# The GpSimd result-scatter loop of the expert phase and its scratch storage

A Trainium2 kernel in raw Bass, reviewed for correctness before it was run.

## The reference

~~~python
import numpy as np
import jax
import jax.numpy as jnp
def _softmax(x, axis=-1):
    return jax.nn.softmax(x, axis=axis)
def _gelu(x):
    return jax.nn.gelu(x, approximate=True)
def _silu(x):
    return jax.nn.silu(x)
def _sigmoid(x):
    return jax.nn.sigmoid(x)
def _layernorm(x, axis=-1, eps=1e-05):
    m = jnp.mean(x, axis=axis, keepdims=True)
    v = jnp.var(x, axis=axis, keepdims=True)
    return (x - m) / jnp.sqrt(v + eps)
def _scatter_add(tgt, idx, src, axis=0):
    return tgt.at[idx].add(src)
def _segment_sum(src, seg, n):
    return jax.ops.segment_sum(src, seg, n)
kernel_name = 'mk_seq_preln_d1_jaxref_r8_80a1b8'
def setup_inputs(seed: int=0):
    np.random.seed(seed)
    _w = jnp.asarray
    def _L0_attn_setup():
        import jax, jax.numpy as jnp
        import numpy as np
        HEAD_NUM = 16
        key = jax.random.key(seed)
        ks = jax.random.split(key, 9)
        B, S, D = (4, 256, 128)
        def xavier(k, shape):
            limit = jnp.sqrt(6.0 / (shape[0] + shape[1]))
            return jax.random.uniform(k, shape, jnp.float32, -limit, limit)
        return {'x': jax.random.normal(ks[0], (B, S, D), jnp.float32), 'Wq': xavier(ks[1], (D, D)), 'bq': jnp.zeros((D,), jnp.float32), 'Wk': xavier(ks[2], (D, D)), 'bk': jnp.zeros((D,), jnp.float32), 'Wv': xavier(ks[3], (D, D)), 'bv': jnp.zeros((D,), jnp.float32), 'Wo': xavier(ks[4], (D, D)), 'bo': jnp.zeros((D,), jnp.float32)}
    _L0_attn_in = _L0_attn_setup()
    def _L0_ffn_setup():
        import jax, jax.numpy as jnp
        import numpy as np
        B, S, D, F, E = (2, 256, 128, 512, 8)
        LN_EPS = 1e-05
        def _layer_norm(x, gamma, beta):
            mu = jnp.mean(x, axis=-1, keepdims=True)
            var = jnp.mean(jnp.square(x - mu), axis=-1, keepdims=True)
            return (x - mu) * jax.lax.rsqrt(var + LN_EPS) * gamma + beta
        key = jax.random.key(seed)
        ks = jax.random.split(key, 8)
        def xavier(k, shape):
            fan_in, fan_out = (shape[-1], shape[-2])
            a = jnp.sqrt(6.0 / (fan_in + fan_out))
            return jax.random.uniform(k, shape, jnp.float32, -a, a)
        return {'tgt': jax.random.normal(ks[0], (B, S, D), jnp.float32), 'Wr': xavier(ks[1], (E, D)), 'br': jnp.zeros((E,), jnp.float32), 'W1': xavier(ks[2], (E, F, D)), 'b1': jnp.zeros((E, F), jnp.float32), 'W2': xavier(ks[3], (E, D, F)), 'b2': jnp.zeros((E, D), jnp.float32), 'gamma': jnp.ones((D,), jnp.float32), 'beta': jnp.zeros((D,), jnp.float32)}
    _L0_ffn_in = _L0_ffn_setup()
    _d = {'L0_attn_x': _L0_attn_in['x'], 'L0_attn_Wq': _L0_attn_in['Wq'], 'L0_attn_bq': _L0_attn_in['bq'], 'L0_attn_Wk': _L0_attn_in['Wk'], 'L0_attn_bk': _L0_attn_in['bk'], 'L0_attn_Wv': _L0_attn_in['Wv'], 'L0_attn_bv': _L0_attn_in['bv'], 'L0_attn_Wo': _L0_attn_in['Wo'], 'L0_attn_bo': _L0_attn_in['bo'], 'L0_ffn_Wr': _L0_ffn_in['Wr'], 'L0_ffn_br': _L0_ffn_in['br'], 'L0_ffn_W1': _L0_ffn_in['W1'], 'L0_ffn_b1': _L0_ffn_in['b1'], 'L0_ffn_W2': _L0_ffn_in['W2'], 'L0_ffn_b2': _L0_ffn_in['b2'], 'L0_ffn_gamma': _L0_ffn_in['gamma'], 'L0_ffn_beta': _L0_ffn_in['beta']}
    _x0 = _d['L0_attn_x']
    _d['L0_attn_x'] = jax.random.normal(jax.random.fold_in(jax.random.key(seed), 1), (8, 512, 128), dtype=_x0.dtype)
    del _x0
    return _d
def reference(L0_attn_x, L0_attn_Wq, L0_attn_bq, L0_attn_Wk, L0_attn_bk, L0_attn_Wv, L0_attn_bv, L0_attn_Wo, L0_attn_bo, L0_ffn_Wr, L0_ffn_br, L0_ffn_W1, L0_ffn_b1, L0_ffn_W2, L0_ffn_b2, L0_ffn_gamma, L0_ffn_beta):
    def _L0_attn_ref(x, Wq, bq, Wk, bk, Wv, bv, Wo, bo):
        import jax, jax.numpy as jnp
        import numpy as np
        HEAD_NUM = 16
        B, S, D = x.shape
        H = HEAD_NUM
        hd = D // H
        def proj(W, b):
            return (x @ W.T + b).reshape(B, S, H, hd).transpose(0, 2, 1, 3)
        Q, K, V = (proj(Wq, bq), proj(Wk, bk), proj(Wv, bv))
        scale = 1.0 / jnp.sqrt(jnp.float32(hd))
        scores = jnp.einsum('bhqd,bhkd->bhqk', Q, K) * scale
        attn = jax.nn.softmax(scores, axis=-1)
        out = jnp.einsum('bhqk,bhkd->bhqd', attn, V)
        out = out.transpose(0, 2, 1, 3).reshape(B, S, D)
        return out @ Wo.T + bo
    def _L0_ffn_ref(tgt, Wr, br, W1, b1, W2, b2, gamma, beta):
        import jax, jax.numpy as jnp
        import numpy as np
        B, S, D, F, E = (2, 256, 128, 512, 8)
        LN_EPS = 1e-05
        def _layer_norm(x, gamma, beta):
            mu = jnp.mean(x, axis=-1, keepdims=True)
            var = jnp.mean(jnp.square(x - mu), axis=-1, keepdims=True)
            return (x - mu) * jax.lax.rsqrt(var + LN_EPS) * gamma + beta
        logits = jnp.einsum('bsd,ed->bse', tgt, Wr) + br
        top_v, top_i = jax.lax.top_k(logits, 2)
        top_w = jax.nn.softmax(top_v, axis=-1)
        n_exp = logits.shape[-1]
        router_w = jnp.sum(jax.nn.one_hot(top_i, n_exp, dtype=top_w.dtype) * top_w[..., None], axis=-2)
        h = jnp.einsum('bsd,efd->bsef', tgt, W1) + b1
        h = jax.nn.relu(h)
        o = jnp.einsum('bsef,edf->bsed', h, W2) + b2
        tgt2 = jnp.einsum('bsed,bse->bsd', o, router_w)
        return _layer_norm(tgt + tgt2, gamma, beta)
    x = L0_attn_x
    x = x + _L0_attn_ref(_layernorm(x, axis=-1), L0_attn_Wq, L0_attn_bq, L0_attn_Wk, L0_attn_bk, L0_attn_Wv, L0_attn_bv, L0_attn_Wo, L0_attn_bo)
    x = x + _L0_ffn_ref(_layernorm(x, axis=-1), L0_ffn_Wr, L0_ffn_br, L0_ffn_W1, L0_ffn_b1, L0_ffn_W2, L0_ffn_b2, L0_ffn_gamma, L0_ffn_beta)
    return x
_drawn_inputs = setup_inputs
def setup_inputs(seed=0):
    import zlib
    import numpy as np
    out = dict(_drawn_inputs(seed))
    spreads = {'L0_attn_bq': (0.0, 0.478),
     'L0_attn_bk': (0.0, 0.8),
     'L0_attn_bv': (0.0, 0.1),
     'L0_attn_bo': (0.0, 0.1),
     'L0_ffn_br': (0.0, 0.1),
     'L0_ffn_b1': (0.0, 0.1),
     'L0_ffn_b2': (0.0, 0.1),
     'L0_ffn_gamma': (1.0, 0.2),
     'L0_ffn_beta': (0.0, 0.1)}
    factors = {}
    for name, (base, spread) in spreads.items():
        noise = np.random.default_rng([zlib.crc32(name.encode()), seed]).standard_normal(out[name].shape)
        drawn = base * np.exp(spread * noise) if base else spread * noise
        out[name] = jnp.asarray(drawn.astype(out[name].dtype))
    for name, factor in factors.items():
        out[name] = (out[name] * factor).astype(out[name].dtype)
    return out
~~~

## The kernel before

This version passed the check below.

Parts that the change does not touch are left out, as marked.

~~~python
from contextlib import ExitStack
import numpy as np
import concourse.bass as bass
from concourse import mybir
ALU = mybir.AluOpType
ACT = mybir.ActivationFunctionType
F32 = mybir.dt.float32
F32R = mybir.dt.float32r
U32 = mybir.dt.uint32
I32 = mybir.dt.int32
AX_X = mybir.AxisListType.X
ds = bass.ds
P = 128
B, S, D = 8, 512, 128
H = 16
HD = D // H
TILES = S // P
QUADS = H // 4
GROUPS = QUADS * TILES
E = 8
F = 512
FC = F // P
N = B * S
HALVES = 2
SLOTS = HALVES * P
REGION = N + SLOTS
GOALS = 4
TAILS = E // HALVES
ROW = D + 4
NOWHERE = 1 << 20
SCALE = float(np.float32(1.0) / np.sqrt(np.float32(HD)))
EPS = 1e-5
SCORE_ROWS = 3 * HD
SHIFT_ROW = SCORE_ROWS
ST_LAG = 5
PV_LAG = 7
FIRST_BEAT = -11
LAST_BEAT = GROUPS * (B - 1) + 46
LOOP_FROM = 37
LOOPS = 5
SIDES = 14
HIGHS = 10
PLACE_STEPS = 1 + TILES + 5
S_BANKS = 3
ST_BANKS = 2
PT_SLOTS = 4
# ... lines 47 to 72 left out
SIDE = {}
# ... lines 74 to 117 left out
def layer(nc, x, Wq, bq, Wk, bk, Wv, bv, Wo, bo, Wr, br, W1, b1, W2, b2, gamma, beta, out):
    sent = nc.dram_tensor("sent", (E * REGION, ROW), F32, kind="Internal").ap()
    results = nc.dram_tensor("results", (2 * N, D), F32, kind="Internal").ap()
    unread = nc.dram_tensor("unread", (HALVES, TILES), F32, kind="Internal").ap()
    with ExitStack() as ctx:
        def sb(name, shape, dt=F32):
            return ctx.enter_context(nc.sbuf_tensor(name, shape, dt))
# ... lines 125 to 146 left out
def attention(nc, x, Wq, bq, Wk, bk, Wv, bv, Wo, bo, Wr, br, W1, b1, W2, beta, kept, sent):
    xres, ident, fill = kept.xres, kept.ident, kept.fill
    with ExitStack() as ctx:
        def sb(name, shape, dt=F32):
            return ctx.enter_context(nc.sbuf_tensor(name, shape, dt))
        def sem(name):
            return ctx.enter_context(nc.semaphore(name))
        def psum(name, banks=1):
            return ctx.enter_context(nc.psum_tensor(name, [P, banks, 512], F32))
# ... lines 156 to 173 left out
        eps = sb("eps", [P, TILES])
        zero4, minus_mean, shift = sb("zero4", [P, TILES]), sb("minus_mean", [P, TILES]), sb("shift", [P, TILES])
        minus_mean2, shift2 = sb("minus_mean2", [P, TILES]), sb("shift2", [P, TILES])
        wraw = kept.xn2[:, 0:4, :]
# ... lines 178 to 224 left out
        tokens_i = sb("tokens_i", [P, E], I32)
        tail = sb("tail", [P, HALVES, ROW])
        s_psum = psum("s_psum", S_BANKS)
        st_psum = psum("st_psum", ST_BANKS)
# ... lines 229 to 300 left out
        def _(pool):
            def first_norm(t):
                b = t.every(GROUPS, -10, B)
                t.wait(pool, moments_done, b + 1, 1)
                nc.gpsimd.tensor_tensor(vareps[:], moments[:, :, 1], eps[:], ALU.add).then_inc(vareps_done, 1)
                t.wait(pool, vareps_done, b + 1, 1)
                if b > 0:
                    t.wait(pool, xn_done, b, 1)
                nc.gpsimd.tensor_tensor(minus_mean[:], zero4[:], moments[:, :, 0], ALU.subtract)
                nc.gpsimd.tensor_tensor(rstd[:], vareps[:], power[:], ALU.pow).then_inc(rstd_done, 1)
                t.wait(pool, rstd_done, b + 1, 1)
# ... lines 312 to 316 left out
            nc.gpsimd.memset(power[:], -0.5).then_inc(pool_consts, 1)
            nc.gpsimd.memset(zero4[:], 0.0).then_inc(pool_consts, 1)
            nc.gpsimd.memset(eps[:], EPS).then_inc(pool_consts, 1)
            pool.wait_ge(pool_consts, 3)
# ... lines 321 to 344 left out
            def places(t, b):
# ... lines 346 to 351 left out
                t.wait(pool, counts_read, b + 1, 1)
                step(start[:, 0, :], fill[:], zero_e[:], ALU.add)
                for j in range(TILES):
                    step(start[:, j + 1, :] if j < TILES - 1 else fill[:], start[:, j, :], counts[:, 1, j, :], ALU.add)
                step(place[:], start[:], counts[:, 0], ALU.add)
                step(picked[:], hot[:], place[:].unsqueeze(2).to_broadcast([P, TILES, 2, E]), ALU.mult)
                for half in (4, 2):
                    step(picked[:, :, :, 0:half], picked[:, :, :, 0:half], picked[:, :, :, half:2 * half], ALU.add)
                step(placef[:], picked[:, :, :, 0], picked[:, :, :, 1], ALU.add)
                assert steps[0] == PLACE_STEPS
            def beat(t):
                if t.every(GROUPS, -10, B) is not None and t.T > -10:
                    first_norm(t)
                if (b := t.every(GROUPS, -8, B)) is not None:
# ... lines 366 to 369 left out
                    nc.gpsimd.tensor_tensor(xres[:, at, :], xres[:, at, :],
                                            bob[:].unsqueeze(1).to_broadcast([P, TILES, D]), ALU.add)\
                        .then_inc(xbo_done, 1)
                if (b := t.every(GROUPS, 35, B)) is not None:
                    t.wait(pool, moments2_done, b + 1, 1)
                    nc.gpsimd.tensor_tensor(vareps2[:], moments2[:, :, 1], eps[:], ALU.add).then_inc(vareps2_done, 1)
                    t.wait(pool, vareps2_done, b + 1, 1)
                    nc.gpsimd.tensor_tensor(minus_mean2[:], zero4[:], moments2[:, :, 0], ALU.subtract)
                    nc.gpsimd.tensor_tensor(rstd2[:], vareps2[:], power[:], ALU.pow).then_inc(rstd2_done, 1)
                    t.wait(pool, rstd2_done, b + 1, 1)
                    nc.gpsimd.tensor_tensor(shift2[:], minus_mean2[:], rstd2[:], ALU.mult).then_inc(shift2_done, 1)
                if (b := t.every(GROUPS, 37, B)) is not None:
                    t.wait(pool, xn2_done, b + 1, 1)
                    nc.gpsimd.tensor_tensor(goal[:], goal[:], step[:], ALU.add).then_inc(goal_next, 1)
                    t.wait(pool, goal_next, b + 1, 1)
                    nc.gpsimd.tensor_tensor(xrow[:, :, :, D].bitcast(U32), goal[:], zero[:], ALU.add)\
                        .then_inc(goal_set, 1)
                    at = t.tiles(b)
                    if b == 0:
                        pool.wait_ge(later_loaded, 16)
                    nc.gpsimd.tensor_tensor(xres[:, at, :], xres[:, at, :], kept.beta[:].unsqueeze(1)
                                            .to_broadcast([P, TILES, D]), ALU.add)
                if (b := t.every(GROUPS, 44, B)) is not None:
                    places(t, b)
                if (b := t.every(GROUPS, 46, B)) is not None:
                    t.wait(pool, placeu_done, b + 1, 1)
                    t.wait(pool, goal_set, b + 1, 1)
                    t.wait(pool, xn2_kept, b + 1, 1)
                    nc.gpsimd.tensor_tensor(fence[:], zero[:], zero[:], ALU.add)
                    for k in range(2):
                        for j in range(TILES):
# ... lines 401 to 498 left out
        def _(dve):
# ... lines 500 to 560 left out
            def beat(t):
# ... lines 562 to 573 left out
                if (q := t.every(4, 4, QUADS * B)) is not None:
                    c = q % QUADS
                    t.wait(dve, shift_turned, q + 1, QUADS)
                    nc.vector.tensor_tensor(qs[:, c, :], turn_psum[:, 0, :], qs[:, c, :].bitcast(F32), ALU.add)\
                        .then_inc(shift_added, 1)
                if (q := t.every(4, 14, QUADS * B)) is not None:
# ... lines 580 to 590 left out
                if side_task(t.T):
                    kind, of = side_task(t.T)
                    i = SIDE[kind, of]
                    if kind in ("K", "Q"):
# ... lines 595 to 601 left out
                        nc.vector.scalar_tensor_tensor(
                            out=kst[:] if kind == "K" else qs[:, c, :], in0=side_psum[:, 0, :],
                            scalar=bcol[:, QUADS * w + c:QUADS * w + c + 1], in1=hm[:].bitcast(F32),
                            op0=ALU.add, op1=ALU.subtract).then_inc(side_done, 1)
                    elif kind in ("XT", "OT"):
                        hi, lo = (xth, xtl) if kind == "XT" else (oth, otl)
# ... lines 608 to 610 left out
                    elif kind == "V":
# ... lines 612 to 615 left out
                        nc.vector.tensor_tensor(
                            vst[:, :, 8 * c:8 * c + 8, 0:HD],
                            side_psum[:, 0, 0:2 * P].rearrange("p (j g d) -> p j g d", j=TILES, d=HD),
                            bvb[:, 64 * c:64 * c + 64].rearrange("p (g d) -> p g d", d=HD).unsqueeze(1)
                            .to_broadcast([P, TILES, 8, HD]), ALU.add).then_inc(side_done, 1)
                    elif kind == "O":
                        t.wait(dve, side_made, i + 1, SIDES)
                        t.wait(dve, xbo_done, of + 1, 1)
                        at = t.tiles(of)
                        nc.vector.tensor_tensor(
                            xres[:, at, :], side_psum[:, 0, :].rearrange("p (j d) -> p j d", j=TILES),
                            xres[:, at, :], ALU.add).then_inc(side_done, 1)
                if (b := t.every(GROUPS, -11, B)) is not None and b > 0:
                    dve.wait_ge(x_loaded, 16 * (B - 1))
# ... lines 630 to 642 left out
            def route(t):
# ... lines 644 to 651 left out
                if (b := t.every(GROUPS, 39, B)) is not None:
                    t.wait(dve, logits_made, b + 1, 1)
                    nc.vector.tensor_tensor(
                        logits[:], turn_psum[:, 0, 0:TILES * E].rearrange("p (j e) -> p j e", e=E),
                        brb[:].unsqueeze(1).to_broadcast([P, TILES, E]), ALU.add).then_inc(logits_read, 1)
                if t.every(GROUPS, 40, B) is not None:
                    for j in range(TILES):
# ... lines 659 to 665 left out
                if (b := t.every(GROUPS, 42, B)) is not None:
# ... lines 667 to 676 left out
                    t.wait(dve, hot_done, b + 1, 1)
                    nc.vector.tensor_tensor(load[:], hot[:, :, 0, :], hot[:, :, 1, :], ALU.add).then_inc(load_done, 1)
                    t.wait(dve, gate1_done, b + 1, 1)
                    nc.vector.tensor_copy(xrow[:, 0, :, D + 1], gsum[:])
# ... lines 681 to 741 left out
                    t.wait(pe, max_done, s_bank_last_user(k) + 1, 4 * GROUPS)
                mm(s_psum[:, s_bank(k), :], qs[:, q % QUADS, P * (n % 4):P * (n % 4) + P], ks[:, g, q % QUADS, :],
                   start=True, stop=True).then_inc(s_made, 1)
            def scores_t(t, g):
                n = t.st()
                if n is None:
                    return
                k, q = 4 * n + g, n // 4
                if n % 4 == 0 and g == 0:
                    t.wait(pe, shift_added, q + 1, QUADS)
                if k == 0:
                    pe.wait_ge(high, 2 * E)
                if k >= ST_BANKS:
                    t.wait(pe, exp_done, k - ST_BANKS + 1, 4 * GROUPS)
                mm(st_psum[:, k % ST_BANKS, :], ks[:, g, q % QUADS, P * (n % 4):P * (n % 4) + P], qs[:, q % QUADS, :],
                   start=True, stop=True).then_inc(st_made, 1)
            def turn(t):
                if (q := t.every(4, 4, QUADS * B)) is not None:
                    t.wait(pe, max_done, 16 * q + 16, 4 * GROUPS)
                    if q - 2 > 0:
                        t.wait(pe, o_normed, q - 2, QUADS)
                    if (b := t.every(GROUPS, 40, B)) is not None:
                        t.wait(pe, logits_read, b + 1, 1)
                    if (b := t.every(GROUPS, 44, B)) is not None:
                        t.wait(pe, counts_read, b + 1, 1)
                    if q == 0:
                        pe.wait_ge(b1_read, 1)
                    for j in range(TILES):
                        ins = nc.tensor.transpose(turn_psum[:, 0, P * j:P * j + P], mneg[:, q % 2, j, :], ident[:])
                    ins.then_inc(shift_turned, 1)
                if (q := t.every(4, 14, QUADS * B)) is not None:
                    t.wait(pe, pv_copied, q + 1, QUADS)
                    if isinstance(t.turn, int) and (b := t.every(GROUPS, 42, B)) is not None:
                        t.wait(pe, logits_read, b + 1, 1)
                    if q + 3 <= QUADS * B:
                        t.wait(pe, shift_added, q + 3, QUADS)
                    else:
                        t.wait(pe, o_normed, q, QUADS)
                    for j in range(TILES):
                        ins = nc.tensor.transpose(turn_psum[:, 0, P * j:P * j + P], pvs[:, q % 2, P * j:P * j + P],
                                                  ident[:])
                    ins.then_inc(o_turned, 1)
                if (b := t.every(GROUPS, 39, B)) is not None:
                    t.wait(pe, side_done, SIDE["X2T", b] + 1, SIDES)
                    t.wait(pe, o_normed, min(QUADS * b + 7, QUADS * B), QUADS)
                    if isinstance(t.turn, int) and b > 0:
                        t.wait(pe, counts_read, b, 1)
                    for j in range(TILES):
                        ins = mm(turn_psum[:, 0, E * j:E * j + E], xt2[:, P * j:P * j + P], wrt[:],
                                 start=True, stop=True)
                    ins.then_inc(logits_made, 1)
                if (b := t.every(GROUPS, 43, B)) is not None:
                    t.wait(pe, load_done, b + 1, 1)
                    t.wait(pe, o_normed, min(QUADS * b + 8, QUADS * B), QUADS)
                    flat = load[:].rearrange("p j e -> p (j e)")
                    mm(turn_psum[:, 0, 0:TILES * E], before[:], flat, start=True, stop=True)
                    mm(turn_psum[:, 0, TILES * E:2 * TILES * E], ones_sq[:], flat, start=True, stop=True)\
                        .then_inc(counts_made, 1)
            def side(t):
                if not side_task(t.T):
                    return
                kind, of = side_task(t.T)
                i = SIDE[kind, of]
                t.wait(pe, side_done, i, SIDES)
                c = of % QUADS
                if kind == "XT":
                    t.wait(pe, xn_done, of + 1, 1)
                    for j in range(TILES):
                        ins = nc.tensor.transpose(side_psum[:, 0, P * j:P * j + P], xn[:, j, :], ident[:])
                elif kind in ("K", "Q"):
                    w = 0 if kind == "K" else 1
                    ins = split3(side_psum[:, 0, :], wh[:, w, c, :], wl[:, w, c, :], xth[:], xtl[:])
                elif kind == "X2T":
                    t.wait(pe, xn2_done, of + 1, 1)
                    for j in range(TILES):
                        ins = nc.tensor.transpose(side_psum[:, 0, P * j:P * j + P], xrow[:, 0, j, 0:D], ident[:])
                elif kind == "V":
                    for j in range(TILES):
                        cols = slice(64 * (of % 2), 64 * (of % 2) + 64)
                        ins = split3(side_psum[:, 0, 64 * j:64 * j + 64], xth[:, P * j:P * j + P],
                                     xtl[:, P * j:P * j + P], wvh[:, cols], wvl[:, cols])
                elif kind == "OT":
                    t.wait(pe, o_normed, QUADS * (of + 1), QUADS)
                    for j in range(TILES):
                        ins = nc.tensor.transpose(side_psum[:, 0, P * j:P * j + P], onorm[:, j, :], ident[:])
                else:
                    for j in range(TILES):
                        ins = split3(side_psum[:, 0, P * j:P * j + P], oth[:, P * j:P * j + P],
                                     otl[:, P * j:P * j + P], woh[:], wol[:])
                ins.then_inc(side_made, 1)
            def values(t):
                n = t.pv()
                if n is None:
                    return
                q = n // 4
                t.wait(pe, exp_done, 4 * n + 4, 4 * GROUPS)
                if n % 4 == 0:
                    t.wait(pe, side_done, SIDE["V", q // 2] + 1, SIDES)
                    if q > 0:
                        t.wait(pe, pv_copied, q, QUADS)
                for g in range(4):
                    ins = mm(pv_psum[32 * g:32 * g + 32, 0, :], vst[:, n % 4, 4 * (q % QUADS) + g, :],
                             pt[:, n % PT_SLOTS, g, :], start=(n % 4 == 0), stop=(n % 4 == 3))
                ins.then_inc(pv_made, 1)
            def beat(t):
                scores(t, 0)
                scores_t(t, 0)
                scores(t, 1)
                scores_t(t, 1)
                scores(t, 2)
                turn(t)
                side(t)
                scores_t(t, 2)
                scores(t, 3)
                scores_t(t, 3)
                values(t)
                for n in expert_weights(t):
                    if n % E == 0:
                        pe.wait_ge((w1_loaded, w2_loaded)[n // E], 16)
                    if n >= 2:
                        pe.wait_ge(high, n - 1)
                        pe.wait_ge(low, min(n - 1, E))
                    for c in range(FC):
                        src = w1raw[:, FC * n + c, :] if n < E else w2raw[:, n - E, P * c:P * c + P]
                        ins = nc.tensor.transpose(weights_bank(n)[:, P * c:P * c + P], src, ident[:])
                    ins.then_inc(turned, 1)
                if t.T == 2:
                    pe.wait_ge(b1_loaded, 16)
                    nc.tensor.transpose(turn_psum[:, 0, 0:E * FC], b1raw, ident[0:E * FC, 0:E * FC])\
                        .then_inc(b1_turned, 1)
            beats(pe, beat)
            kept.count_turns("tensor", pe, table_ready)
def experts(nc, gamma, b2, kept, sent, results, unread, out):
    with ExitStack() as ctx:
        def sb(name, shape, dt=F32):
            return ctx.enter_context(nc.sbuf_tensor(name, shape, dt))
        def sem(name):
            return ctx.enter_context(nc.semaphore(name))
        def psum(name, banks=1):
            return ctx.enter_context(nc.psum_tensor(name, [P, banks, 512], F32))
        ident, w1h, w1l, w2t, b1c = kept.ident, kept.w1h, kept.w1l, kept.w2t, kept.b1c
        gammab, b2b = sb("gammab", [P, D]), sb("b2b", [P, E, D])
        eps2, power2 = sb("eps2", [P, TILES]), sb("power2", [P, TILES])
        lot = sb("lot", [P, HALVES, ROW])
        goals = sb("goals", [P, GOALS, HALVES, 2], U32)
        ysum = sb("ysum", [P, HALVES, D])
        xh, xl = sb("xh", [P, SLOTS], F32R), sb("xl", [P, SLOTS], F32R)
        hid = sb("hid", [P, FC, SLOTS])
        res = sb("res", [P, HALVES, D])
        goal_now = sb("goal_now", [P, HALVES], U32)
        got = sb("got", [P, 2, TILES * B, D])
        z1 = sb("z1", [P, TILES, D])
        z = sb("z", [P, 2, TILES, D])
        stats3 = sb("stats3", [P, 2, TILES, 6])
        moments3 = sb("moments3", [P, 2, TILES, 2])
        vareps3, rstd3 = sb("vareps3", [P, 2, TILES]), sb("rstd3", [P, 2, TILES])
        zero4, minus_mean, shift3 = sb("zero4b", [P, TILES]), sb("minus_mean3", [P, 2, TILES]), sb("shift3", [P, 2, TILES])
        normed = sb("normed", [P, 2, TILES, D])
        scaled = sb("scaled", [P, 2, TILES, D])
        h_psum = psum("h_psum", FC)
        y_psum = psum("y_psum", HALVES)
        x_psum = psum("x_psum")
        const_ready, b2_loaded, y_summed = sem("const_ready"), sem("b2_loaded"), sem("y_summed")
        rows_stored = [sem(f"rows_stored{h}") for h in range(HALVES)]
        lot_loaded, lot_turned, goals_taken = (sem(n) for n in ("lot_loaded", "lot_turned", "goals_taken"))
        xh_done, xl_done, h_made, relu_act, y_made, y_done = (
            sem(n) for n in ("xh_done", "xl_done", "h_made", "relu_act", "y_made", "y_done"))
        got_in = [sem("got_in_even"), sem("got_in_odd")]
        z1_done, z_done, s3_done, m3_done, v3_done, r3_done = (
            sem(n) for n in ("z1_done", "z_done", "s3_done", "m3_done", "v3_done", "r3_done"))
        n_done, g_done, fin_done, stored, shift_done = (
            sem(n) for n in ("n_done", "g_done", "fin_done", "stored", "shift3_done"))
        block = ctx.enter_context(nc.Block())
        def counts_of(name, eng):
            turns = kept.turns[name]
            first = [0]
            for e in range(E):
                first.append(eng.snap(turns[e] + first[e], min_val=e + 1, max_val=LOTS))
            return turns, first
        LOTS = 2 * N // SLOTS + E
        sent_e = sent.rearrange("(e r) c -> e r c", e=E)
        def stored_count(lots):
            return lots * 16 + 16
        @block.sync
        def _(sp):
            turns, first = counts_of("sync", sp)
            def load(v, src):
                sp.wait_ge(lot_turned, v + 1)
                sp.wait_ge(goals_taken, v + 1)
                sp.dma_start(lot[:], src.rearrange("(h p) c -> p h c", p=P)).then_inc(lot_loaded, 16)
            for e in range(E):
                with sp.Fori(0, turns[e]) as i:
                    at = sp.snap(i * SLOTS, min_val=0, max_val=N - SLOTS)
                    v = sp.snap(first[e] + i, min_val=0, max_val=LOTS)
                    load(v, sent_e[e, ds(at, SLOTS), :])
            total = first[E]
            load(total, sent_e[0, 0:SLOTS, :])
            got_from = results.rearrange("(k t p) d -> p k t d", k=2, p=P)
            def fetch(at, parity):
                for k in range(2):
                    sp.dma_start(got[:, k, at, :], got_from[:, k, at, :]).then_inc(got_in[parity], 16)
            for h in range(HALVES):
                sp.wait_ge(rows_stored[h], stored_count(total))
            for b in range(2):
                fetch(slice(b * TILES, b * TILES + TILES), b)
            with sp.Fori(1, B // 2) as pair:
                for parity in range(2):
                    at = sp.snap((pair * 2 + parity) * TILES, min_val=2 * TILES, max_val=(B - 1) * TILES)
                    sp.wait_ge(got_in[parity], pair * 32)
                    fetch(ds(at, TILES), parity)
            out_tiles = out.rearrange("b (j p) d -> p b j d", p=P)
            with sp.Fori(0, B) as b:
                to = sp.snap(b + 0, min_val=0, max_val=B - 1)
                at = sp.snap(b * TILES, min_val=0, max_val=(B - 1) * TILES)
                sp.wait_ge(fin_done, b + 1)
                sp.dma_start(out_tiles[:, ds(to, 1)], got[:, 0:1, ds(at, TILES), :]).then_inc(stored, 16)
            sp.wait_ge(stored, 16 * B)
        @block.gpsimd
        def _(pool):
            nc.gpsimd.memset(eps2[:], EPS)
            nc.gpsimd.memset(power2[:], -0.5)
            nc.gpsimd.memset(zero4[:], 0.0).then_inc(const_ready, 1)
            pool.wait_ge(const_ready, 1)
            for h in range(HALVES):
                pool.dma_start(unread[h:h + 1, :], zero4[0:1, :]).then_inc(rows_stored[h], stored_count(0))
            turns, first = counts_of("gpsimd", pool)
            for e in range(E):
                with pool.Fori(0, turns[e]) as i:
                    u = first[e] + i
                    for h in range(HALVES):
                        pool.wait_ge(y_done, (u * HALVES + h + 1) * 2)
                        nc.gpsimd.indirect_dma_start(
                            out=results, out_offset=bass.IndirectOffsetOnAxis(
                                ap=goal_now[:, h:h + 1], axis=0),
                            in_=res[:, h, :], in_offset=None, bounds_check=2 * N - 1, oob_is_err=False)\
                            .then_inc(rows_stored[h], 16)
            def scale(b, parity):
                pool.wait_ge(m3_done, b + 1)
                nc.gpsimd.tensor_tensor(vareps3[:, parity], moments3[:, parity, :, 1], eps2[:], ALU.add).then_inc(v3_done, 1)
                nc.gpsimd.tensor_tensor(minus_mean[:, parity], zero4[:], moments3[:, parity, :, 0], ALU.subtract)\
                    .then_inc(v3_done, 1)
                pool.wait_ge(v3_done, b * 2 + 2)
                nc.gpsimd.tensor_tensor(rstd3[:, parity], vareps3[:, parity], power2[:], ALU.pow).then_inc(r3_done, 1)
                pool.wait_ge(r3_done, b + 1)
                nc.gpsimd.tensor_tensor(shift3[:, parity], minus_mean[:, parity], rstd3[:, parity], ALU.mult)\
                    .then_inc(shift_done, 1)
            def total_of(b, parity):
                pool.wait_ge(g_done, b + 1)
                at = tiles(b)
                nc.gpsimd.tensor_tensor(got[:, 0, at, :], scaled[:, parity], kept.xres[:, at, :], ALU.add)\
                    .then_inc(fin_done, 1)
            scale(0, 0)
            scale(1, 1)
            with pool.Fori(1, B // 2) as pair:
                for parity in range(2):
                    scale(pair * 2 + parity, parity)
                    total_of(pair * 2 + parity - 2, parity)
            total_of(B - 2, 0)
            total_of(B - 1, 1)
        @block.scalar
        def _(act):
            act.wait_ge(lot_loaded, 16)
            act.dma_start(b2b[:], b2.rearrange("(a e) d -> a e d", a=1).to_broadcast([P, E, D])).then_inc(b2_loaded, 16)
            act.dma_start(gammab[:], gamma.rearrange("(a d) -> a d", a=1).to_broadcast([P, D])).then_inc(b2_loaded, 16)
            turns, first = counts_of("scalar", act)
            def split_high(count):
                act.wait_ge(lot_turned, count)
                nc.scalar.copy(xh[:], x_psum[:, 0, 0:SLOTS]).then_inc(xh_done, 1)
            split_high(2)
            for e in range(E):
                with act.Fori(0, turns[e]) as i:
                    u = first[e] + i
                    for f in range(FC):
                        act.wait_ge(h_made, u * FC + f + 1)
                        nc.scalar.activation(hid[:, f, :], h_psum[:, f, 0:SLOTS], ACT.Relu,
                                             bias=b1c[:, FC * e + f:FC * e + f + 1]).then_inc(relu_act, 1)
                    split_high(u + 3)
            def norm(b, parity):
                act.wait_ge(shift_done, b + 1)
                for j in range(TILES):
                    ins = nc.scalar.activation(normed[:, parity, j, :], z[:, parity, j, :], ACT.Identity,
                                               bias=shift3[:, parity, j:j + 1], scale=rstd3[:, parity, j:j + 1])
                ins.then_inc(n_done, 1)
            with act.Fori(0, B // 2) as pair:
                for parity in range(2):
                    norm(pair * 2 + parity, parity)
        @block.vector
        def _(dve):
            nc.vector.memset(z1[:, 0, 0:1], 0.0).then_inc(y_summed, HALVES)
            nc.vector.memset(z1[:, 0, 1:2], 0.0).then_inc(goals_taken, 1)
            nc.vector.memset(z1[:, 0, 2:3], 0.0).then_inc(lot_turned, 1)
            turns, first = counts_of("vector", dve)
            def split_low(count):
                dve.wait_ge(xh_done, count)
                nc.vector.tensor_tensor(xl[:], x_psum[:, 0, 0:SLOTS], xh[:].bitcast(F32), ALU.subtract)\
                    .then_inc(xl_done, 1)
            def take_goals(v):
                dve.wait_ge(lot_loaded, v * 16 + 16)
                nc.vector.tensor_copy(goals[:, ds(v & (GOALS - 1), 1)],
                                      lot[:, :, D:D + 2].bitcast(U32).unsqueeze(1)).then_inc(goals_taken, 1)
            take_goals(0)
            split_low(1)
            for e in range(E):
                if e == 0:
                    dve.wait_ge(b2_loaded, 16 * 2)
                with dve.Fori(0, turns[e]) as i:
                    u = first[e] + i
                    take_goals(u + 1)
                    split_low(u + 2)
                    for h in range(HALVES):
                        dve.wait_ge(y_made, u * HALVES + h + 1)
                        nc.vector.tensor_tensor(ysum[:, h, :], y_psum[:, h, 0:D], b2b[:, e, :], ALU.add)\
                            .then_inc(y_summed, 1)
                        dve.wait_ge(rows_stored[h], stored_count(u))
                        dve.wait_ge(y_summed, u * HALVES + HALVES + h + 1)
                        nc.vector.tensor_copy(goal_now[:, h:h + 1], goals[:, u & (GOALS - 1), h, 0:1])\
                            .then_inc(y_done, 1)
                        nc.vector.tensor_scalar(res[:, h, :], ysum[:, h, :],
                                                goals[:, u & (GOALS - 1), h, 1:2].bitcast(F32), None,
                                                ALU.mult).then_inc(y_done, 1)
            def scale(b, parity):
                if not isinstance(b, int) or b > 1:
                    dve.wait_ge(fin_done, b - 1)
                dve.wait_ge(n_done, b + 1)
                nc.vector.tensor_tensor(scaled[:, parity], normed[:, parity],
                                        gammab[:].unsqueeze(1).to_broadcast([P, TILES, D]), ALU.mult).then_inc(g_done, 1)
            def combine(b, parity, fetched):
                dve.wait_ge(got_in[parity], fetched * 32)
                at = tiles(b)
                nc.vector.tensor_tensor(z1[:], got[:, 0, at, :], kept.xn2[:, at, :], ALU.add).then_inc(z1_done, 1)
                dve.wait_ge(z1_done, b + 1)
                if not isinstance(b, int) or b > 1:
                    dve.wait_ge(n_done, b - 1)
                nc.vector.tensor_tensor(z[:, parity], z1[:], got[:, 1, at, :], ALU.add).then_inc(z_done, 1)
                dve.wait_ge(z_done, b + 1)
                for j in range(TILES):
                    ins = nc.vector.bn_stats(stats3[:, parity, j, :], z[:, parity, j, :])
                ins.then_inc(s3_done, 1)
                dve.wait_ge(s3_done, b + 1)
                if not isinstance(b, int) or b > 1:
                    scale(b - 2, parity)
                for j in range(TILES):
                    ins = nc.vector.bn_aggr(moments3[:, parity, j, :], stats3[:, parity, j, :])
                ins.then_inc(m3_done, 1)
            combine(0, 0, 1)
            combine(1, 1, 1)
            combine(2, 0, 2)
            combine(3, 1, 2)
            with dve.Fori(2, B // 2) as pair:
                for parity in range(2):
                    combine(pair * 2 + parity, parity, pair + 1)
            scale(B - 2, 0)
            scale(B - 1, 1)
        @block.tensor
        def _(pe):
            mm = nc.tensor.matmul
            turns, first = counts_of("tensor", pe)
            def turn_lot(v):
                pe.wait_ge(lot_loaded, v * 16 + 16)
                for h in range(HALVES):
                    ins = nc.tensor.transpose(x_psum[:, 0, P * h:P * h + P], lot[:, h, 0:D], ident[:])
                ins.then_inc(lot_turned, 1)
            turn_lot(0)
            for e in range(E):
                with pe.Fori(0, turns[e]) as i:
                    u = first[e] + i
                    pe.wait_ge(xh_done, u + 1)
                    pe.wait_ge(xl_done, u + 1)
                    for f in range(FC):
                        k = FC * e + f
                        dst = h_psum[:, f, 0:SLOTS]
                        mm(dst, w1h[:, k, :], xh[:], start=True, stop=False)
                        mm(dst, w1h[:, k, :], xl[:], start=False, stop=False)
                        mm(dst, w1l[:, k, :], xh[:], start=False, stop=True).then_inc(h_made, 1)
                    turn_lot(u + 1)
                    for h in range(HALVES):
                        pe.wait_ge(y_summed, u * HALVES + h + 1)
                        for f in range(FC):
                            if h == 0:
                                pe.wait_ge(relu_act, u * FC + f + 1)
                            ins = mm(y_psum[:, h, 0:D], hid[:, f, P * h:P * h + P], w2t[:, FC * e + f, :],
                                     start=(f == 0), stop=(f == FC - 1))
                        ins.then_inc(y_made, 1)
_INS = ["L0_attn_x", "L0_attn_Wq", "L0_attn_bq", "L0_attn_Wk", "L0_attn_bk", "L0_attn_Wv", "L0_attn_bv",
        "L0_attn_Wo", "L0_attn_bo", "L0_ffn_Wr", "L0_ffn_br", "L0_ffn_W1", "L0_ffn_b1", "L0_ffn_W2",
        "L0_ffn_b2", "L0_ffn_gamma", "L0_ffn_beta"]
def kernel(**inputs):
# ... lines 1129 to 1134 left out
    for name in _INS:
        a = _np.ascontiguousarray(inputs[name])
        arrays[f"in_{name}_dram"] = a
        args.append(nc.dram_tensor(f"in_{name}_dram", a.shape, _mybir.dt.from_np(a.dtype), kind="ExternalInput").ap())
    args.append(nc.dram_tensor("out_0_dram", (B, S, D), _mybir.dt.float32, kind="ExternalOutput").ap())
# ... lines 1140 to 1143 left out
~~~

## The change

The change gives the expert phase the fence that the attention phase already has before its GpSimd scatters. After GpSimd has waited for the Vector engine to publish a half lot, it runs a tiny add into a scratch column and only then issues the indirect DMA that writes the rows to `results`. The add uses the constant zeros in `zero4`. No data, semaphore or DMA operand is meant to change.

~~~diff
--- before.py
+++ after.py
@@ -888,8 +888,9 @@
         xh, xl = sb("xh", [P, SLOTS], F32R), sb("xl", [P, SLOTS], F32R)
         hid = sb("hid", [P, FC, SLOTS])
         res = sb("res", [P, HALVES, D])
         goal_now = sb("goal_now", [P, HALVES], U32)
+        fence2 = sb("fence2", [P, HALVES])
         got = sb("got", [P, 2, TILES * B, D])
         z1 = sb("z1", [P, TILES, D])
         z = sb("z", [P, 2, TILES, D])
         stats3 = sb("stats3", [P, 2, TILES, 6])
@@ -969,8 +970,9 @@
                 with pool.Fori(0, turns[e]) as i:
                     u = first[e] + i
                     for h in range(HALVES):
                         pool.wait_ge(y_done, (u * HALVES + h + 1) * 2)
+                        nc.gpsimd.tensor_tensor(fence2[:, 0:1], zero4[:, 0:1], zero4[:, 0:1], ALU.add)
                         nc.gpsimd.indirect_dma_start(
                             out=results, out_offset=bass.IndirectOffsetOnAxis(
                                 ap=goal_now[:, h:h + 1], axis=0),
                             in_=res[:, h, :], in_offset=None, bounds_check=2 * N - 1, oob_is_err=False)\
~~~

## The check

The check is the build for the chip, then a run in the instruction-level simulator with its race detector on. The run must end, and the outputs must be finite and agree with the reference within bounds. The ways it can end:

A. it passes
B. a data race: two accesses to the same memory (SBUF, PSUM or DRAM) that nothing orders, a PSUM bank conflict among them
C. a semaphore race: a wait that different increments can meet, or an increment or clear that is not ordered with a wait and can change what the wait sees
D. deadlock or hang: instructions wait on each other for ever, whether the build finds the cycle, the simulator stops, or the run times out
E. NaN or inf turns up in an output or on the way
F. wrong values: finite, but they differ from the reference by more than the check allows
G. a read of memory that was never written or still holds another tile's data, or an access out of bounds
H. the build refuses the kernel: no space, an operand or instruction that the hardware rules do not allow, or a check of the builder such as low-precision accumulation
I. the chip stops the program with an error

## The review, before the run

The change adds one SBUF tensor, `fence2` of `[P, HALVES]` fp32, and one GpSimd instruction per half lot. That instruction runs at most 2 × `LOTS` = 2 × (8192/256 + 8) = 80 times. It carries no `then_inc`.

**Least trusted place: `fence2[:, 0:1]` is written on every trip of both loops.** Both halves use column 0, although the tensor has one column per half.
- Nothing reads `fence2`, so only write-after-write is in question.
- From (u, 0) to (u, 1), GpSimd waits for `y_done >= (2u+2)*2`. The Vector engine reaches that after `dve.wait_ge(rows_stored[h], stored_count(u))` with h = 1.
- That wait needs the h = 1 scatter of lot u−1, which was issued before the fence of (u, 0). No semaphore chain therefore runs from one fence to the next, and only GpSimd's program order separates them.
- From (u, 0) to (u+1, 0) a chain exists through `rows_stored[0]`, provided the scatter is issued after the fence has finished.
- Same engine, same partitions and same address mean that each Q7 core rewrites its own partitions in order. The Trainium skill's GPSIMD Engine Reference warns of reads of partitions that another core wrote, which does not occur here.
- The version that passed already relies on ordered completion on this engine. Only the last of the memsets of `eps2`, `power2` and `zero4` increments `const_ready`, and one wait covers all three.
- Accumulating matmuls into `h_psum` likewise rewrite one address from one engine with no semaphore between them.
- A detector that demands a semaphore even for write-after-write on one engine would report this pair. The kernel's own start-up memsets use disjoint columns of `z1`, so they do not settle the matter.

**Read of `zero4`.** `nc.gpsimd.memset(zero4[:], 0.0).then_inc(const_ready, 1)` and `pool.wait_ge(const_ready, 1)` come before the loop. Nothing writes `zero4` afterwards. Its other readers are the `unread` DMAs and `scale`. The read is initialised and ordered.

**Scatter operands.** `goal_now[:, h:h+1]` and `res[:, h, :]` are written by the Vector engine with one `y_done` increment each.
- The wait `(u * HALVES + h + 1) * 2` counts both: 2 for (0, 0), 4 for (0, 1), 6 for (1, 0).
- The wait still stands before the fence and the DMA in GpSimd's stream, so the fence cannot let the DMA go early. The attention phase already uses wait, fence, scatter in this order.
- Overwriting `res` and `goal_now` is still guarded by `rows_stored[h] >= 16u+16`.

**Semaphore counts.** `rows_stored[h]` starts from the `unread` DMA with 16 and gains 16 per lot. SP's final wait for `16*total+16` still matches. `y_done`, `y_summed` and `goals_taken` are untouched. The fence waits on nothing, so it adds no cycle.

**Space and layout.** `fence2` takes 8 bytes per partition.
- The experts' tensors come to about 60 KB, of which `got` is 32 KB. The kept tensors that can be sized from the code shown (`xres`, `xn2`, `w1h`, `w1l`, `w2t`) add about 80 KB, well under the roughly 208 KB usable.
- Later tensors move, but 4-byte alignment holds.
- The shift also moves which former attention bytes `got` and `z1` overlay. That reuse across the two phases already existed and does not depend on exact offsets.

**Instruction legality.** It is an SBUF-only fp32 `tensor_tensor` add on GpSimd with `[128, 1]` operands. PSUM is not involved, shapes match, and partitions start at 0 everywhere. The same opcode and ALU op appear in `scale`.

**Numerics.** 0 + 0 goes into a tensor nobody reads, so outputs cannot change and no NaN can arise.

Every path that carries data is unchanged. The one open point is how strictly write-after-write on one in-order engine is judged. Ordered completion on GpSimd argues that it is accepted.

Chances: A 62%, B 31%, C 1%, D 2%, E 0.5%, F 1%, G 1%, H 1%, I 0.5%.

Forecast: A.

## The result

The version failed with a data race.

~~~text
RaceCondition: Single-core race (core 0)
WRITE(fence2) without proper synchronization with prior op WRITE(fence2) which is Pool instruction #283, but this WRITE is only synchronized with Pool instructions through #280.
Prior Instruction I-6151 :  PL TensorTensor wait:S[y_done]>=R[Pool_tmp_6148] out=[dt.float32@fence2_set:[[2, 128], [1, 1]]] in=[dt.float32@zero4b_set:[[4, 128], [1, 1]], dt.float32@zero4b_set:[[4, 128], [1, 1]]] op=AluOpType.add 
Current Instruction I-6160 :  PL TensorTensor wait:S[y_done]>=R[Pool_tmp_6157] out=[dt.float32@fence2_set:[[2, 128], [1, 1]]] in=[dt.float32@zero4b_set:[[4, 128], [1, 1]], dt.float32@zero4b_set:[[4, 128], [1, 1]]] op=AluOpType.add 
~~~

## The repair

A later version passed the same check. Against the failing version:

~~~diff
--- before.py
+++ after.py
@@ -883,19 +883,18 @@
         gammab, b2b = sb("gammab", [P, D]), sb("b2b", [P, E, D])
         eps2, power2 = sb("eps2", [P, TILES]), sb("power2", [P, TILES])
         lot = sb("lot", [P, HALVES, ROW])
         goals = sb("goals", [P, GOALS, HALVES, 2], U32)
         ysum = sb("ysum", [P, HALVES, D])
         xh, xl = sb("xh", [P, SLOTS], F32R), sb("xl", [P, SLOTS], F32R)
         hid = sb("hid", [P, FC, SLOTS])
         res = sb("res", [P, HALVES, D])
         goal_now = sb("goal_now", [P, HALVES], U32)
-        fence2 = sb("fence2", [P, HALVES])
         got = sb("got", [P, 2, TILES * B, D])
         z1 = sb("z1", [P, TILES, D])
         z = sb("z", [P, 2, TILES, D])
         stats3 = sb("stats3", [P, 2, TILES, 6])
         moments3 = sb("moments3", [P, 2, TILES, 2])
         vareps3, rstd3 = sb("vareps3", [P, 2, TILES]), sb("rstd3", [P, 2, TILES])
         zero4, minus_mean, shift3 = sb("zero4b", [P, TILES]), sb("minus_mean3", [P, 2, TILES]), sb("shift3", [P, 2, TILES])
         normed = sb("normed", [P, 2, TILES, D])
         scaled = sb("scaled", [P, 2, TILES, D])
@@ -965,19 +964,19 @@
             pool.wait_ge(const_ready, 1)
             for h in range(HALVES):
                 pool.dma_start(unread[h:h + 1, :], zero4[0:1, :]).then_inc(rows_stored[h], stored_count(0))
             turns, first = counts_of("gpsimd", pool)
             for e in range(E):
                 with pool.Fori(0, turns[e]) as i:
                     u = first[e] + i
                     for h in range(HALVES):
                         pool.wait_ge(y_done, (u * HALVES + h + 1) * 2)
-                        nc.gpsimd.tensor_tensor(fence2[:, 0:1], zero4[:, 0:1], zero4[:, 0:1], ALU.add)
+                        pool.wait_ge(const_ready, 1)
                         nc.gpsimd.indirect_dma_start(
                             out=results, out_offset=bass.IndirectOffsetOnAxis(
                                 ap=goal_now[:, h:h + 1], axis=0),
                             in_=res[:, h, :], in_offset=None, bounds_check=2 * N - 1, oob_is_err=False)\
                             .then_inc(rows_stored[h], 16)
             def scale(b, parity):
                 pool.wait_ge(m3_done, b + 1)
                 nc.gpsimd.tensor_tensor(vareps3[:, parity], moments3[:, parity, :, 1], eps2[:], ALU.add).then_inc(v3_done, 1)
                 nc.gpsimd.tensor_tensor(minus_mean[:, parity], zero4[:], moments3[:, parity, :, 0], ALU.subtract)\
~~~

## Which parts matter

Each of these was run through the same check:

- only the part of the repair at lines 974 to 974 (from `nc.gpsimd.tensor_tensor(fence2[:, 0:1], zero4[:, 0:1], zero4[:, 0:1], `) of the failing version: passed the check

## Why

**The cause.** The fault is the added line:

`nc.gpsimd.tensor_tensor(fence2[:, 0:1], zero4[:, 0:1], zero4[:, 0:1], ALU.add)`

It writes the same column for both halves of every lot, it has no `then_inc`, and nothing on GpSimd waits for an earlier copy to finish before the next one writes. The tool reports this pair: a `TensorTensor` write of `fence2` after another `TensorTensor` write of `fence2`, both on Pool.

**Tracing one lot.** GpSimd waits for `y_done` at 4u+2, writes `fence2`, issues the h = 0 scatter, waits for `y_done` at 4u+4, and writes `fence2` again.

For the second wait to be met, the Vector engine must have passed `dve.wait_ge(rows_stored[h], stored_count(u))` for both halves, which is 16u+16. For u = 0 the two `unread` DMAs supply those counts. For later lots the scatters of lot u−1 supply the last 16 of each. All of these were issued before the first add of lot u. So nothing the second wait observes depends on the first add, and only Pool's program order stands between the two writes.

**The numbers.** For the first lot, the latest increment on a Pool compute instruction that the chain reaches is `const_ready`, on the memset of `zero4`. After that memset come two `unread` DMAs and then the first add, so the add is the third Pool operation after it if the DMAs are numbered and the waits and register operations are not. That fits #280 and #283. The message names no lot and the numbering rule is not shown, so the fit is only suggestive.

**Why the attention fence passed.** That fence writes `fence[:]` once per batch, at beat 46. At beat 35 of the next batch, which is 16 + 35 = 51 on the same count, GpSimd issues the `vareps2` add with `vareps2_done` and waits for it. Completion of a later Pool instruction thus stands between one fence write and the next. The expert loop has no Pool compute instruction that increments a semaphore, so it has no such point.

**The repair.** Replacing the add with `pool.wait_ge(const_ready, 1)` is enough: that line alone passed the check. It removes the only writer of `fence2`, so the race is gone rather than hidden. Deleting the `fence2` allocation is tidying.

The substituted wait orders nothing new. `const_ready` gets its one increment before the loop and the same wait has already been passed. The version before the change passed without any instruction at this place.

**What is not settled.**
- It is not shown whether a fence is needed here for anything the check does not see.
- The message prints the `y_done` wait on the add itself. The run stopped there, so it does not show how the scatter behind the second add would have been judged. The scatter behind the first add stands earlier in Pool's stream, and the message does not name it. The same shape in the attention phase passed.
- Giving each half its own column would leave lot u and lot u+1 writing one column, with no completion of the add observed (not run). An increment and a wait on the add would be another candidate (not run).

## On a chip

Probably no harm on a chip: by the code both writes store 0 + 0 and nothing reads `fence2`. The Trainium skill's GPSIMD Engine Reference says each core takes its own 16 partitions of every instruction and begins the next after its share of the last, so no core rewrites another core's bytes. The failing version was not run on a chip.

## The review in hindsight

The review picked the right line, found that "only GpSimd's program order separates them", and gave B 31%, but forecast A. The step that went wrong was "The version that passed already relies on ordered completion on this engine."

The memsets it cited write three different tensors. What they show is that a wait on the increment of a later Pool compute instruction covers the earlier ones. They do not show that a write may follow an overlapping write with no increment observed in between. The `h_psum` matmuls are another engine accumulating, and nothing shown carries their treatment over to Pool.

It cited "The attention phase already uses wait, fence, scatter in this order" for the scatter's operands, where it holds, but did not look at what stands between two attention fences. There the `vareps2_done` increment and GpSimd's wait on it, in the printed code, order one fence write before the next. The expert loop has no counterpart. The steps of `scale` also show the kernel pairing dependent Pool operations with an increment and a wait.

The lot-to-lot chain was accepted on the proviso that the scatter is issued after the fence has finished, and no line provides that.

## What to carry to other kernels

A scratch write that nobody reads is still a write, and the race detector compares it with the next write of the same bytes, even on one GpSimd queue. When an instruction is copied into a loop, look for an increment on it, or on a later compute instruction of its engine, that this engine has observed, directly or through another engine, before it runs again. When the same idiom passes elsewhere, find the wait that orders its repeats there before taking it as proof.
